# A change to a kernel

A Trainium2 kernel in Tile. Each change is traced through the code before it is run; then its result is given, and at the end why.

## The inputs

The reference program's inputs, by name, type and shape:

~~~text
x: float32 [4, 256, 256]
ctx_2048: float32 [4, 64, 256]
itok_BxS_0_1023: int32 [4, 256]
L0_xattn_ln_w: float32 [256]
L0_xattn_ln_b: float32 [256]
L0_xattn_wq: float32 [2048, 256]
L0_xattn_wq_scale: float32 []
L0_xattn_q_in_scale: float32 [256]
L0_xattn_wqx: float32 [2048, 256]
L0_xattn_wqx_scale: float32 []
L0_xattn_qx_in_scale: float32 [256]
L0_xattn_wk: float32 [1024, 256]
L0_xattn_wk_scale: float32 []
L0_xattn_k_in_scale: float32 [256]
L0_xattn_wv: float32 [1024, 256]
L0_xattn_wv_scale: float32 []
L0_xattn_v_in_scale: float32 [256]
L0_xattn_w_kv_x: float32 [2048, 256]
L0_xattn_qln_w: float32 [128]
L0_xattn_qln_b: float32 [128]
L0_xattn_kln_w: float32 [128]
L0_xattn_kln_b: float32 [128]
L0_xattn_qxln_w: float32 [128]
L0_xattn_qxln_b: float32 [128]
L0_xattn_kxln_w: float32 [128]
L0_xattn_kxln_b: float32 [128]
L0_xattn_wproj: float32 [256, 4096]
L0_xattn_proj_w_scale: float32 []
L0_xattn_proj_in_scale: float32 []
L0_xattn_proj_smooth: float32 [4096]
L0_ffn_gate_weight: float32 [32, 256]
L0_ffn_gate_up_proj: float32 [32, 192, 256]
L0_ffn_down_proj: float32 [32, 256, 96]
L0_ffn_similarity: float32 [32, 32]
L1_xattn_W_kvc: float32 [256, 64]
L1_xattn_W_dq: float32 [256, 96]
L1_xattn_W_uq: float32 [96, 2048]
L1_xattn_W_qr: float32 [96, 1024]
L1_xattn_W_uk: float32 [64, 2048]
L1_xattn_W_kr: float32 [64, 64]
L1_xattn_W_uv: float32 [64, 2048]
L1_xattn_W_o: float32 [2048, 256]
L1_ffn_wq_gate: int32 [704, 256]
L1_ffn_s_gate: float32 [704]
L1_ffn_wq_up: int32 [704, 256]
L1_ffn_s_up: float32 [704]
L1_ffn_wq_down: int32 [256, 704]
L1_ffn_s_down: float32 [256]
~~~

## The kernel

This version passes the check below. Parts that the changes do not touch are left out, as marked.

~~~python
import math
from contextlib import ExitStack
import concourse.bass as bass
from concourse import mybir
from concourse.masks import make_identity
F32 = mybir.dt.float32
F32R = mybir.dt.float32r
BF16 = mybir.dt.bfloat16
U16 = mybir.dt.uint16
U32 = mybir.dt.uint32
I32 = mybir.dt.int32
AF = mybir.ActivationFunctionType
ALU = mybir.AluOpType
AX = mybir.AxisListType
PSUM, DRAM = bass.MemoryType.PSUM, bass.MemoryType.DRAM
P = 128
B, S, H = 4, 256, 256
SC = 64
NT = B * S // P
KC = H // P
EPS = 1e-5
NH, D = 16, 128
FP8_MAX = 448.0
NE, TOPK, NSEL, DFF = 32, 8, 4, 96
CAP = 256
SPARE = B * S * NSEL
EW = 2
THRESHOLD = 0.5
KVC, QC, R = 64, 96, 64
LOOKBACK = 8
NEG = -1e30
HID = 704
HC = (HID + P - 1) // P
COLS = {}
_at = 0
for _name, _n in (
    ("ln_w", 2), ("ln_b", 2), ("in_scale", 8),
    ("qln_w", 1), ("qln_b", 1), ("kln_w", 1), ("kln_b", 1),
    ("qxln_w", 1), ("qxln_b", 1), ("kxln_w", 1), ("kxln_b", 1),
    ("smooth", 32), ("s_gate", HC), ("s_up", HC),
    ("ws", 4), ("proj_in", 1), ("proj_w", 1),
):
# ... lines 43 to 49 stand in the diff
    "Pq0": 23827, "Pk0": 23743, "Pv0": 24145, "Px0": 23806, "Bq0": 24006, "Bk0": 23809, "Bx0": 23993, "V0": 24396,
    "H0": 24012, "WA0": 24312, "WB0": 24475, "NA0": 24319, "NB0": 24479, "Nq00": 24618, "Tq00": 25056, "Nq01": 24538,
    "Tq01": 24938, "Nq02": 24482, "Tq02": 24878, "Nq03": 24613, "Tq03": 25043, "Eq0": 25305, "Nk00": 24404,
    "Tk00": 24676, "Nk01": 24476, "Tk01": 24720, "Ek0": 24889, "Nx00": 24495, "Tx00": 24987, "Nx01": 24528,
    "Tx01": 24747, "Nx02": 24526, "Tx02": 24935, "Nx03": 24517, "Tx03": 25030, "Ex0": 25045, "Pq1": 24704,
    "Pk1": 24697, "Pv1": 24696, "Px1": 24676, "Bq1": 24836, "Bk1": 24831, "Bx1": 24751, "V1": 24990, "H1": 24868,
    "WA1": 24950, "WB1": 24923, "NA1": 25052, "NB1": 24999, "Nq10": 25131, "Tq10": 25643, "Nq11": 25140,
    "Tq11": 25674, "Nq12": 25158, "Tq12": 25693, "Nq13": 25166, "Tq13": 25850, "Eq1": 26000, "Nk10": 25139,
    "Tk10": 25617, "Nk11": 25132, "Tk11": 25418, "Ek1": 25723, "Nx10": 25130, "Tx10": 25440, "Nx11": 25121,
    "Tx11": 25508, "Nx12": 25112, "Tx12": 25445, "Nx13": 25117, "Tx13": 25332, "Ex1": 25657, "S00": 26970,
    "M00": 27025, "E000": 27144, "E001": 27142, "S01": 26813, "M01": 26922, "E010": 27114, "E011": 27121, "R0": 27644,
    "Z000": 27905, "Z001": 27797, "W00": 28048, "C00": 28332, "Z010": 28103, "Z011": 28452, "W01": 28838,
    "C01": 29029, "G0": 29401, "K00": 29621, "K01": 29613, "S10": 27958, "M10": 28050, "E100": 28540, "E101": 28304,
    "S11": 27652, "M11": 27921, "E110": 28064, "E111": 28073, "R1": 29331, "Z100": 29785, "Z101": 29775, "W10": 30260,
    "C10": 30269, "Z110": 29904, "Z111": 29400, "W11": 30071, "C11": 30218, "G1": 30750, "K10": 31001, "K11": 30961,
    "X0": 25869, "X1": 26216, "XM": 26391, "XS": 26439, "XE": 27016, "XA": 27342, "XR": 27735, "XZ": 28316,
    "Xt": 28581, "XC": 28896, "Xg": 29612, "L00": 30063, "L01": 30212, "L10": 29976, "L11": 30164, "Ra0": 31135,
    "Rb0": 31251, "Rc0": 31267, "Rd0": 31426, "RS0": 31460, "Ra1": 30327, "Rb1": 30443, "Rc1": 30474, "Rd1": 31059,
    "RS1": 31306, "Oc0": 31844, "Oc1": 31850, "Oo0": 31940, "Oo1": 31941, "Y": 32213, "HQa0": 20968, "HQb0": 21428,
    "HQa1": 21623, "HQb1": 21947, "HKa0": 21542, "HKb0": 22196, "HKa1": 21729, "HKb1": 22152, "HVa0": 23449,
    "HVb0": 24601, "HVa1": 23427, "HVb1": 25180, "HXa0": 23082, "HXb0": 23531, "HXa1": 23614, "HXb1": 24701,
    "HOa0": 26949, "HOb0": 28085, "HOa1": 28217, "HOb1": 28809, "HOa2": 27463, "HOb2": 29699, "HOa3": 27076,
    "HOb3": 28431, "HOa4": 30015, "HOb4": 30222, "HOa5": 29679, "HOb5": 30566, "HOa6": 26951, "HOb6": 27840,
    "HOa7": 27146, "HOb7": 27575, "LB00": -24553, "LA00": -19160, "LE00": 12108, "LP00": 14587, "LN00": 19113,
    "LB10": 19722, "LA10": 19798, "LE10": 20448, "LP10": 20825, "LN10": 21283, "LT0": 21549, "LB01": -3213,
    "LA01": 5204, "LE01": 15675, "LP01": 18382, "LN01": 19177, "LB11": 19717, "LA11": 19770, "LE11": 19814,
    "LP11": 20337, "LN11": 20728, "LT1": 21575, "QA00": 21892, "QA01": 21989, "QA02": 21883, "QA03": 21853,
    "Qa0": 22606, "Qb0": 22850, "Qc0": 23781, "Qd0": 23963, "QS0": 24388, "QA10": 20814, "QA11": 20805, "QA12": 20810,
    "QA13": 20955, "Qa1": 21398, "Qb1": 21570, "Qc1": 21938, "Qd1": 22034, "QS1": 22278, "CK": 23366, "CB": 23486,
    "CH": 23506, "CW": 23558, "CM": 23743, "CN0": 24040, "CT0": 24271, "CN1": 24179, "CT1": 24735, "CN2": 24024,
    "CT2": 24783, "CN3": 24109, "CT3": 24655, "CE": 24963, "CV0": 20550, "CC0": 20789, "CV1": 17767, "CC1": 18033,
}
SHIFT = [
    [-6971, -5059, -2667, -290, 4019, 6394, 8326, 10675, 15028, 17396, 21781, 24118, 28454, 30820, 35189, 37511],
    [-2297, -1723, -949, -830, 390, 11384, 6171, -14452, -18768, -7536, -25729, -37717, -10582, -11648, -25039, -47801],
    [-2369, -1414, -1118, -830, 16700, 12309, -21856, -3743, -7138, -1443, -471, -18193, -8189, -26890, -33267, -20539],
    [142, -216, 472, -28, -14103, -16224, -25338, -31989, -40093, -52437, -51072, -48659, -53558, -43320, -57364, -46810],
    [-2105, -4420, 6958, 12409, -824, 6003, -13139, 13828, -665, 4357, -1616, 3322, -797, -16202, 6900, -508],
    [1117, 10090, -4940, 3388, -2505, 19537, -1912, -13631, -2053, 7255, 3077, -20013, 2616, -11252, -14542, -19376],
    [-1609, 2662, -2239, 13606, 1325, -8654, 16063, 1657, 1543, 10352, -7576, -7731, 1487, -339, 15214, -15514],
    [-8873, 2004, -12427, -5080, 737, 5537, 11427, 17497, -365, -2659, -2596, 358, -1105, 404, 22674, -1601],
    [-3175, 28132, -13875, -12986, -1690, 15726, -5159, -4940, -1522, -5549, 25554, 18167, -1660, -3034, -16517, -13017],
    [-1589, 2448, 6251, -22345, -1534, -368, 8588, 1244, -2452, 24050, 15944, 5141, -1463, -26684, -3450, -6455],
    [-1693, -4596, -3952, -1461, 712, 11719, -11756, 19942, 805, -11416, 9057, 17668, 810, 2291, 4757, -8331],
]
def build(tc, ctx, t, out):
    nc = tc.nc
    const = ctx.enter_context(tc.tile_pool(name="const", bufs=1))
    small = ctx.enter_context(tc.tile_pool(name="small", bufs=3))
    ln = ctx.enter_context(tc.tile_pool(name="ln", bufs=2))
    psum = ctx.enter_context(tc.tile_pool(name="psum", bufs=8, space=PSUM))
    def bank(name):
        return psum.tile([P, 512], F32, tag="bank", name=name)
    xs = const.tile([P, NT, H], F32, name="xs")
    cols = const.tile([P, NCOL], F32, name="cols")
    ctxT = const.tile([P, KC, B * SC], F32, name="ctxT")
    def col(name, i=0, rows=P):
        at = COLS[name][0] + i
        return cols[:rows, at : at + 1]
    ident = const.tile([P, P], F32, name="ident")
    make_identity(nc, ident[:])
    mhalf = const.tile([P, 16], F32, name="mhalf")
    nc.gpsimd.memset(mhalf[:], -0.5)
    gateT = const.tile([P, KC, NE], F32, name="gateT")
    simb = const.tile([P, P], F32, name="simb")
    def load_router():
        nc.sync.dma_start(gateT[:], t["gateT"].rearrange("(k p) n -> p k n", p=P))
        nc.gpsimd.memset(simb[:], 0.0)
        for j in range(NSEL):
            nc.sync.dma_start(simb[j * NE : (j + 1) * NE, j * NE : (j + 1) * NE], t["sim"])
    route = ctx.enter_context(tc.tile_pool(name="route", bufs=1))
    tv = route.tile([P, NT, TOPK], F32, name="tv")
    ti = route.tile([P, NT, TOPK], U32, name="ti")
    tif = route.tile([P, NT, TOPK], F32, name="tif")
    member = route.tile([P, NT, NE], BF16, name="member")
    spot = route.tile([P, NT, NSEL], F32, name="spot")
    room = route.tile([P, NT, NSEL], F32, name="room")
    to = route.tile([P, NT, NSEL], F32, name="to")
    goal = route.tile([P, NT, NSEL], I32, name="goal")
    slot = route.tile([P, NT, NSEL], I32, name="slot")
# ... lines 130 to 133 left out
    before = route.tile([P, P], BF16, name="before")
# ... lines 135 to 146 left out
        nc.vector.tensor_scalar(base[:], iota[:], float(CAP // P), None, ALU.mult)
    dram = ctx.enter_context(tc.tile_pool(name="dram", bufs=1, space=DRAM))
    rows_in = dram.tile([NE * CAP + SPARE, H], F32, name="rows_in")
    rows_out = dram.tile([NE * CAP, H], F32, name="rows_out")
    zeros = const.tile([P, H], F32, name="zeros")
    nc.gpsimd.memset(zeros[:], 0.0)
    def clear_rows(i, n=4):
        step = NE * CAP // P // n
        nc.sync.dma_start(
            rows_in[: NE * CAP, :].rearrange("(i p r) d -> i p r d", i=n, r=step)[i],
            zeros[:].unsqueeze(1).to_broadcast([P, step, H]),
        )
    def rstd_of(dst, var, name):
        n = var.shape[-1]
        ve = small.tile([P, n], F32, tag="ve", name=f"ve_{name}")
        nc.vector.tensor_scalar(ve[:], var, EPS, None, ALU.add)
        nc.gpsimd.tensor_tensor(dst, ve[:], mhalf[:, :n], ALU.pow)
    def layer_norm(dst, src, name):
        st = small.tile([P, 6], F32, tag="ln_st", name=f"ln_st_{name}")
        nc.vector.bn_stats(st[:], src)
        mv = small.tile([P, 2], F32, tag="ln_mv", name=f"ln_mv_{name}")
        nc.vector.bn_aggr(mv[:], st[:])
        rs = small.tile([P, 1], F32, tag="ln_rs", name=f"ln_rs_{name}")
        rstd_of(rs[:], mv[:, 1:2], name)
        nc.vector.tensor_scalar(dst, src, mv[:, 0:1], rs[:], ALU.subtract, ALU.mult)
    def transposed_rows(dst, name, pairs=range(NT // 2), rows=None):
        for m in pairs:
            ps = bank(f"ps_{name}_{m}")
            psv = ps[:].rearrange("p (n k s) -> p n k s", n=2, k=KC)
            for i in range(2):
                n = 2 * m + i
                xn = ln.tile([P, H], F32, tag="xn", name=f"xn_{name}_{n}")[:] if rows is None else rows[:, n, :]
                layer_norm(xn, xs[:, n, :], f"{name}_{n}")
                for k in range(KC):
                    nc.tensor.transpose(psv[:, i, k, :], xn[:, k * P : (k + 1) * P], ident[:])
            dv = dst[:, :, 2 * m * P : (2 * m + 2) * P].rearrange("p k (n s) -> p n k s", n=2)
            for i in range(2):
                if i == 0:
                    nc.vector.tensor_copy(dv[:, i], psv[:, i])
                else:
                    nc.scalar.copy(dv[:, i], psv[:, i])
    def fp8_round(pool, dst, yb, shape, name):
        nc.vector.tensor_scalar(yb, yb, FP8_MAX, -FP8_MAX, ALU.min, ALU.max)
        cb = pool.tile([P, *shape], BF16, tag="fp8_c", bufs=2, name=f"fp8_c_{name}")
        nc.vector.tensor_scalar(cb[:].bitcast(U16), yb.bitcast(U16), 0x7F80, None, ALU.bitwise_and)
        nc.vector.tensor_scalar(cb[:], cb[:], 2.0**-6, 1.5 * 2.0**4, ALU.max, ALU.mult)
        nc.vector.tensor_tensor(yb, yb, cb[:], ALU.add)
        nc.gpsimd.tensor_tensor(dst, yb, cb[:], ALU.subtract)
    def softmax_rows(dst, src, scale, name):
        mx = small.tile([P, 8], F32, tag="sr_mx", name=f"sr_mx_{name}")
        nc.vector.tensor_reduce(mx[:], src, AX.X, ALU.max)
        nc.vector.tensor_tensor(dst, src, mx[:].unsqueeze(2).to_broadcast([P, 8, SC]), ALU.subtract)
        nc.scalar.activation(dst, dst, AF.Exp, scale=scale)
        sm = small.tile([P, 8], F32, tag="sr_sm", name=f"sr_sm_{name}")
        nc.vector.tensor_reduce(sm[:], dst, AX.X, ALU.add)
        nc.vector.reciprocal(sm[:], sm[:])
        nc.gpsimd.tensor_tensor(dst, dst, sm[:].unsqueeze(2).to_broadcast([P, 8, SC]), ALU.mult)
    order = ExitStack()
    order.enter_context(tc.manual_schedule())
    moe = ctx.enter_context(ExitStack())
    by_batch = moe.enter_context(tc.tile_pool(name="batch", bufs=B))
    xq = [by_batch.tile([P, 4, KC, S], F32R, tag="batch", name=f"xq_{b}") for b in range(B)]
    one = moe.enter_context(tc.tile_pool(name="l0one", bufs=1))
    class Route:
        def __init__(self, b):
            self.b, self.name = b, f"{b}"
            self.n = slice(2 * b, 2 * b + 2)
            self.tile, self.banks = {}, {}
            self.kept = None
        def piece(self, j):
            if self.kept is None:
                self.kept = by_batch.tile([P, 4, KC, S], F32, tag="batch", name=f"kept_{self.name}")
            return self.kept[:, j]
        def xn(self, i):
            return self.piece(0)[:, i, :]
        def xT(self):
            return self.piece(1)
        def oh(self):
            return self.piece(2).rearrange("p i (k e) -> p i k e", k=TOPK)
        def pr(self):
# ... lines 227 to 233 stand in the diff
                self.banks[name] = bank(f"ps_{name}_{self.name}")
            return self.banks[name]
        def stats(self, i):
            nc.vector.bn_stats(self.get("st", [P, 2, 6])[:, i, :], xs[:, 2 * self.b + i, :])
        def mean(self, i):
            nc.vector.bn_aggr(self.get("mv", [P, 2, 2])[:, i, :], self.get("st", [P, 2, 6])[:, i, :])
        def eps(self):
            nc.vector.tensor_scalar(self.get("ve", [P, 2])[:], self.get("mv", [P, 2, 2])[:, :, 1], EPS, None, ALU.add)
        def power(self):
            nc.gpsimd.tensor_tensor(self.get("rs", [P, 2])[:], self.get("ve", [P, 2])[:], mhalf[:, :2], ALU.pow)
        def norm(self, i):
            nc.vector.tensor_scalar(
                self.xn(i), xs[:, 2 * self.b + i, :], self.get("mv", [P, 2, 2])[:, i, 0:1],
                self.get("rs", [P, 2])[:, i : i + 1], ALU.subtract, ALU.mult,
            )
        def turn(self):
            ps = self.bank("m")[:].rearrange("p (k i s) -> p k i s", k=KC, i=2)
            for i in range(2):
                for k in range(KC):
                    nc.tensor.transpose(ps[:, k, i, :], self.xn(i)[:, k * P : (k + 1) * P], ident[:])
        def turned(self):
            nc.scalar.copy(self.xT(), self.bank("m")[:].rearrange("p (k s) -> p k s", k=KC))
        def logits(self):
            lg = self.bank("router")
            for i in range(2):
                for k in range(KC):
                    nc.tensor.matmul(
                        lg[:, i * NE : (i + 1) * NE], self.xT()[:, k, i * P : (i + 1) * P], gateT[:, k, :],
                        start=(k == 0), stop=(k == KC - 1),
                    )
        def largest(self):
            lg = self.bank("router")[:, : 2 * NE].rearrange("p (i e) -> p i e", i=2)
            m = self.get("m", [P, 2])
            nc.vector.tensor_reduce(m[:], lg, AX.X, ALU.max)
            nc.vector.tensor_tensor(self.pr(), lg, m[:].unsqueeze(2).to_broadcast([P, 2, NE]), ALU.subtract)
        def exponential(self):
            nc.scalar.activation(self.pr(), self.pr(), AF.Exp)
        def softmax(self):
            m = self.get("m", [P, 2])
            nc.vector.tensor_reduce(m[:], self.pr(), AX.X, ALU.add)
            nc.vector.reciprocal(m[:], m[:])
            nc.vector.tensor_tensor(self.pr(), self.pr(), m[:].unsqueeze(2).to_broadcast([P, 2, NE]), ALU.mult)
        def choose(self, i):
            n = 2 * self.b + i
            nc.vector.max(tv[:, n, :], self.pr()[:, i, :])
            nc.vector.max_index(ti[:, n, :], tv[:, n, :], self.pr()[:, i, :])
        def choices(self):
            nc.vector.tensor_copy(tif[:, self.n, :], ti[:, self.n, :])
            for i in range(2):
                nc.vector.tensor_tensor(
                    self.oh()[:, i], tif[:, 2 * self.b + i, :].unsqueeze(2).to_broadcast([P, TOPK, NE]),
                    iota[:].unsqueeze(1).to_broadcast([P, TOPK, NE]), ALU.is_equal,
                )
        def members(self):
            with nc.allow_low_precision("zeros and ones"):
                nc.vector.tensor_reduce(
                    member[:, self.n, :], self.oh()[:, :, :NSEL, :].rearrange("p i k e -> p i e k"), AX.X, ALU.add
                )
        def ranks(self):
            rk = self.bank("rank")
            mv = member[:].rearrange("p n e -> p (n e)")
            both = rk[:, : 2 * NE]
            lo, hi = 2 * self.b * NE, (2 * self.b + 1) * NE
            nc.tensor.matmul(both, before[:], mv[:, lo : lo + 2 * NE], start=True, stop=False)
            nc.tensor.matmul(rk[:, NE : 2 * NE], onesb[:], mv[:, lo:hi], start=False, stop=False)
            for n in range(2 * self.b):
                nc.tensor.matmul(
                    both.rearrange("p (i e) -> p i e", i=2), onesb[:],
                    member[:, n, :].unsqueeze(1).to_broadcast([P, 2, NE]), start=False, stop=False,
                )
            nc.tensor.matmul(
                both.rearrange("p (i e) -> p i e", i=2), onesb[:], base[:].unsqueeze(1).to_broadcast([P, 2, NE]),
                start=False, stop=True,
            )
        def places(self):
            rk = self.bank("rank")[:, : 2 * NE].rearrange("p (i e) -> p i e", i=2)
            mine = self.piece(3)[:, :, NE : NE + NSEL * NE].rearrange("p i (k e) -> p i k e", k=NSEL)
            nc.vector.tensor_tensor(
                mine, self.oh()[:, :, :NSEL, :], rk.unsqueeze(2).to_broadcast([P, 2, NSEL, NE]), ALU.mult
            )
# ... lines 314 to 346 left out
    with ExitStack() as l0:
# ... lines 348 to 356 left out
        def load_raw(c, name, wide, eng):
            w = wraw.tile([P, KC, wide], F32, tag=f"raw{wide}", name=f"{name}_{c}")
# ... lines 359 to 363 left out
        def load_context(c, eng=nc.sync):
            for name in ("wvx", "wkx"):
                w = wraw.tile([P, KC, 256], F32, tag="rawx", name=f"{name}_{c}")
                eng.dma_start(w[:], t[name][:, c * 256 : (c + 1) * 256].rearrange("(k p) n -> p k n", p=P))
                raws[c, name] = w
        def load_output(c):
            for j in range(2):
                w = wraw.tile([P, 4, H], F32, tag="raw512", name=f"wp_{c}_{j}")
# ... lines 372 to 418 left out
        PROJ = {"q": (0, "wq", 512), "x": (1, "wqx", 512), "k": (2, "wk", 256), "v": (3, "wv", 256)}
        def high(c, m, k):
            j, name, wide = PROJ[m]
            if (c, m) not in w:
                w[c, m] = wpool.tile([P, KC, 2, wide], F32R, tag=name, name=f"{name}2_{c}")
# ... lines 424 to 467 left out
        class Unit:
            tiles = {}
            def __init__(self, u):
                self.c, self.b = divmod(u, B)
                self.u, self.name = u, f"{u // B}_{u % B}"
                self.norm = {}
            def tile(self, pool, tag, shape, dtype=F32, bufs=None, name=None, key=None):
                key = (key or self.u, name or tag)
                bufs = 16 if tag.startswith("ln_") else bufs
                if key not in self.tiles:
                    self.tiles[key] = pool.tile(shape, dtype, tag=tag, bufs=bufs, name=f"{name or tag}_{self.name}")
                return self.tiles[key]
# ... lines 480 to 491 left out
            def ln_power(self, r, i):
                ve, rs = (self.tile(tiny, n, [P, 1], name=f"{n}_{r}{i}") for n in ("ln_ve", "ln_rs"))
# ... lines 494 to 505 left out
            def fp8(self, name, shape):
                return self.tile(quant, "fp8_y", [P, *shape], BF16, bufs=3, name=name)
# ... lines 508 to 551 left out
            def project(self, m, i):
                b = self.b
                tok = slice(i * P, (i + 1) * P)
                j, _, wide = PROJ[m]
                ps = self.bank(f"p{m}_{i}" if wide == 512 else f"pkv_{i}")
# ... lines 557 to 564 left out
            def sums(self, m, i):
                st = self.tile(tiny, "st", [P, 10, 6], name=f"st_{i}")
                at, nh = self.AT[m]
                ps = self.bank(f"pkv_{i}" if m == "k" else f"p{m}_{i}")
# ... lines 569 to 573 left out
            def stats(self, i):
                self.norm[i] = head_stats(self.tile(tiny, "st", [P, 10, 6], name=f"st_{i}"), 10, f"{self.name}_{i}")
# ... lines 576 to 606 left out
            def four(self, name, g):
                return self.tile(tiny, name, [P, 4], name=f"{name}_{g}")
# ... lines 609 to 713 left out
            def parts(self):
# ... lines 715 to 747 left out
                for i in range(2):
# ... lines 749 to 757 left out
                    for m, (at, nh) in self.AT.items():
                        for h in range(nh):
                            d[f"N{m}{i}{h}"] = (0, lambda m, i, h, at: self.normed(
                                self.bank(f"pkv_{i}" if m == "k" else f"p{m}_{i}"), f"{m}{i}", h, self.norm[i], at), m, i, h, at)
# ... lines 762 to 789 left out
        line, chosen = [], []
        for u in range(4 * B):
# ... lines 792 to 796 left out
            if u >= 3 * B:
                for m, (behind, *call) in enumerate(routes[u - 3 * B].parts()):
                    chosen.append((100 * (behind + WAIT[u - 3 * B]), u, f"route{m:02d}", call))
        line += [(done + behind, *x) for behind, *x in chosen]
        line.sort(key=lambda x: x[:3])
        later = [x for x in line if x[0] > done]
        line = [x for x in line if x[0] <= done]
        followed = {}
        for at, (_, u, name, _) in enumerate(line):
# ... lines 806 to 814 left out
        for (group, c), (at, load, which) in followed.items():
# ... lines 816 to 824 left out
        for at, (_, u, name, (f, *args)) in enumerate(line):
# ... lines 826 to 838 left out
    def load(pool, name, shape, dtype=F32):
        a = pool.tile(shape, dtype, name=f"w_{name}")
        src = t[name]
        if len(shape) == 3:
# ... lines 843 to 846 left out
    with moe as l0:
        wts = l0.enter_context(tc.tile_pool(name="moew", bufs=3, side="right", reuse_waits="tile"))
# ... lines 849 to 907 left out
        def value_fold(m, uvo):
            for b in range(B):
                ps = bank(f"ps_vo_{m}_{b}")
# ... lines 911 to 946 left out
        for _, _, _, (f, *args) in sorted(later, key=lambda x: x[:3]):
# ... lines 948 to 960 left out
                "gu": wts.tile([P, EW, 2, KC, DFF], F32, tag="gu", name=f"wgu_{g}"),
# ... lines 962 to 1030 left out
            some = work.tile([P, 1], F32, name="some", bufs=1)
# ... lines 1032 to 1057 left out
                    nc.tensor.matmul(dst, w["gu"][:, j, m, k, :], x[:, k], start=(k == 0), stop=(k == KC - 1))
# ... lines 1059 to 1103 left out
        with tc.If(nc.values_load(isleft[0:1, 0:1], min_val=0, max_val=1,
# ... lines 1105 to 1113 left out
            for e in range(NE):
                if e % EW == 0:
                    w = expert_weights(e // EW)
                for b, r in enumerate(routes):
                    name = f"left_{e}_{b}"
# ... lines 1119 to 1130 left out
    def back(n):
        for j in range(NSEL):
            y = gath.tile([P, H], F32, tag="y", name=f"y_{n}_{j}")
# ... lines 1134 to 1138 left out
    with ExitStack() as l1:
# ... lines 1140 to 1152 left out
        def rotated(b, hg):
            tok = slice(b * S, (b + 1) * S)
            qr = work.tile([P, 2, S], F32, tag="qr", bufs=4, name=f"l1qr_{b}_{hg}")
            qr2 = work.tile([P, 2, S], F32, tag="qr2", name=f"l1qr2_{b}_{hg}")
            for wt, tab, dst in ((w_qr, cos, qr), (w_qrs, sin, qr2)):
                ps = bank(f"ps_qr_{b}_{hg}")
# ... lines 1159 to 1171 left out
        def scores(b, i, hh, qrs):
            mine = slice(i * P, (i + 1) * P)
            sc = bank(f"ps_ls_{b}_{i}_{hh}")
# ... lines 1175 to 1183 left out
            p = work.tile([P, 8, SC], F32, tag="p", bufs=4, name=f"l1p_{b}_{i}_{hh}")
# ... lines 1185 to 1188 left out
            softmax_rows(p[:], p[:], 1.0, f"l1_{b}_{i}_{hh}")
            return p
        def weighted(b, i, ps_):
            y = bank(f"ps_ly_{b}_{i}")
            for hh, p in enumerate(ps_):
                pt = bank(f"ps_lt_{b}_{i}_{hh}")
# ... lines 1195 to 1198 left out
                pT = work.tile([P, 4, P], F32, tag="pT", bufs=3, name=f"l1pT_{b}_{i}_{hh}")
# ... lines 1200 to 1207 left out
        waiting = []
# ... lines 1209 to 1221 left out
    with ExitStack() as l1:
        one = l1.enter_context(tc.tile_pool(name="ffn1", bufs=1))
        work = l1.enter_context(tc.tile_pool(name="ffn", bufs=2))
        def less_zero_point(name, shape):
            qi = late.tile(shape, I32, name=f"i_{name}")
            wf = one.tile(shape, F32, name=f"w_{name}")
            rows = t[name].shape[0]
# ... lines 1229 to 1243 left out
        for half in range(2):
# ... lines 1245 to 1247 left out
            for c in range(HC):
                m = min(P, HID - c * P)
                pg, pu = bank(f"ps_fg_{half}_{c}"), bank(f"ps_fu_{half}_{c}")
# ... lines 1251 to 1272 left out
def _layout(inputs):
# ... lines 1274 to 1277 left out
    def pieces(v):
        n = -(-v.size // P)
        padded = np.zeros(n * P, v.dtype)
# ... lines 1281 to 1298 left out
    def halves_swapped(w):
        n = w.shape[-1] // R
        return np.ascontiguousarray(w.reshape(-1, n, 2, R // 2)[:, :, ::-1, :]).reshape(w.shape)
    half = R // 2
    inv = (np.float32(1.0) / np.float32(10000.0) ** (np.arange(half, dtype=np.float32) / np.float32(half))).astype(np.float32)
    ang = (np.arange(S, dtype=np.float32)[:, None] * inv).astype(np.float32)
# ... lines 1305 to 1307 left out
    uvT2 = np.zeros((NH, D, 2, KVC), uvT.dtype)
# ... lines 1309 to 1332 left out
def program(inputs):
# ... lines 1334 to 1338 left out
    t = {
        k[3:]: nc.dram_tensor(k, a.shape, mybir.dt.from_np(a.dtype), kind="ExternalInput").ap()
# ... lines 1341 to 1351 left out
~~~

## The check

Each version is built for the chip and then run in the instruction-level simulator with its race detector on. The run must end, and the outputs must be finite and agree with the reference within bounds. A version can fail by a data race, a semaphore race, a deadlock, NaN or inf, wrong values, a read of memory that it has not written, or a refusal by the build. The simulator fills memory that was never written with NaN and refuses most reads of bytes that still belong to an earlier tile. Tile gives a tile its slot at its first write; tiles of one tag take their slots in the order in which the code first writes them, while other ready work may be reordered; a deadlock over slots is found when the kernel is built.

## Change 1, to the kernel above

~~~diff
--- before.py
+++ after.py
@@ -43,7 +43,7 @@
     COLS[_name] = (_at, _n)
     _at += _n
 NCOL = _at
-WAIT = [-8, -4, 0, 2]
+WAIT = [0, 0.5, 1, 1.5]
 LAG = [1.6, 1.6, 1.6, 1.6]
 SPREAD = 150
 PLACE = {
@@ -227,7 +227,7 @@
             return self.piece(3)[:, :, :NE]
         def get(self, tag, shape, dtype=F32):
             if tag not in self.tile:
-                self.tile[tag] = small.tile(shape, dtype, tag="rt_" + tag, bufs=2, name=f"rt_{tag}_{self.name}")
+                self.tile[tag] = small.tile(shape, dtype, tag="rt_" + tag, bufs=B, name=f"rt_{tag}_{self.name}")
             return self.tile[tag]
         def bank(self, name):
             if name not in self.banks:
~~~

### Trace

1. Hunk 1: `WAIT` goes from `[-8, -4, 0, 2]` to `[0, 0.5, 1, 1.5]`. It feeds only `100 * (behind + WAIT[u - 3 * B])`, so it moves route pieces in code order. These pieces touch `xs`, the `kept` tiles (tag `batch`), tag `bank` in PSUM, `member`, `tv`, `ti`, `tif`, and the `rt_` tags. Hunk 2: `get` gives each `rt_` tag `bufs=B`, that is 4 instead of 2.

2. Order inside one route. All pieces of a route shift by one constant, and ties sort by `u` and then `route{m:02d}`. The relative order of norm, turn, turned, logits, largest and so on is therefore what `parts()` gives. A constant shift leaves every write-before-read pair within a route alone.

3. Order between routes. Does `ranks` of batch b read an unwritten `member`? It reads `member[:, n, :]` for n below 2b, plus its own two tiles. Batch 3 reads n = 0..5, written by `members` of routes 0, 1 and 2. If `members` stands at behind X and `ranks` at Y >= X, the writes stand at 100X, 100(X+0.5) and 100(X+1), and the read at 100(Y+1.5). For batch 1 the write is at 100X and the read at 100(Y+0.5). `WAIT` still ascends, so each read follows its writers in code; Tile then supplies the waits. Nothing unwritten is read.

4. Small tiles. Can four routes deadlock over `rt_st`, `rt_mv`, `rt_ve`, `rt_rs` or `rt_m`? With offsets of 50 units, all four routes can be open together. Each route caches one tile per tag in `self.tile`, so there are four tiles per tag in total: `rt_m_0` to `rt_m_3`. Four slots take four tiles with no reuse. `m` serves both `largest` and `softmax`, and its slot is never asked for by another route. Two slots could have been short under this interleaving, but the second hunk supplies one for each.

5. Space. The visible shapes are [P,2,6] at 48 bytes and [P,2,2] and [P,2] at 16 and 8 bytes per partition. Two more slots of each cost at most a few hundred bytes with padding. The pool total is left out, so the sum cannot be formed; the growth is small.

6. Tag `batch`, 4 slots. Four `xq` tiles fill it, and the four `kept` tiles take their slots. Could `kept_0` wait for an `xq` whose last reader stands later? Its old shift was -800 and its new shift is 0, so it is first written later in code than before. `kept_1` moves from -400 to 50. `kept_2` moves from 0 to 100. `kept_3` alone moves earlier, from 200 to 150. It is added to `done`, past the main line if its first `behind` is nonnegative. The `behind` values are left out. Even so, `kept_2` formerly stood at offset 0, earlier than the new 150 of `kept_3`; the `xq` readers belong to projections of the main line. The printed lines show no reader of `xq` after it.

7. PSUM. The pool has eight slots of [P,512] F32, one bank each. Route 0 takes `m` at `turn`, last read in `turned`; `router` from `logits` to `largest`; `rank` from `ranks` to `places`, whose further readers may be hidden. A route in its middle phase holds mostly one bank. Four routes together hold about four, and eight if two overlap in each. Attention banks belong to the line up to `done`. With route 0 moved from -8 to 0, fewer route banks compete with attention than before. Eight slots meet that demand, and no visible piece holds all three banks at once.

8. Split of the line. `later` takes entries above `done`, and `line` takes the rest. More route 0 and 1 pieces now run from `for _, _, _, (f, *args) in sorted(later` instead of inside `l0`. Do they use a pool that has closed? The printed methods use `small`, `by_batch`, `route`, `psum` and `const`. `by_batch` sits in `moe`, re-entered by `with moe as l0`, so it remains open. Route 3, with its old +2, already placed its pieces there through the same methods. `value_fold` uses banks too, but whether its uses stand before the later loop is not printed. Lines 806 to 814, 816 to 824, 826 to 838 and 911 to 946 are left out.

9. Bank zeroing. In `ranks`, one `start=True` covers columns 0..63 and the following matmuls use `start=False`. The Trainium skill says that a first-flag matmul clears the bits of its bank and quadrants. Every route has its own bank, so the interleaving cannot clear another route's sums.

10. Weighing. No printed line yields an unordered access or a slot cycle. The riskiest new access is the simultaneous use of `rt_` tiles by four routes, closed by `bufs=B`. Next is `ranks` reading earlier members, closed by the ascending `WAIT`. Residual risk lies in the hidden `behind` values and bank lifetimes. The forecast is a pass.

Verdict before the run: it passes the check (chance of passing: 77 in 100).

### Result

The version passed the check.

## Why change 1 passed

A near version deadlocked:

~~~text
DeadlockException: Deadlock detected!
Tile rt_mv_2_6001 (needed by I-6002, InstBNStatsAggregate from kernel.py::239) is waiting for a slot of tag 'rt_mv' of pool 'small' (bufs=2); all of that tag's slots are held by rt_mv_0_5978, rt_mv_1_5986.
Tile wgu_3_6587 (needed by I-6589, InstDMACopy from kernel.py::965) is waiting for a slot of tag 'gu' of pool 'moew' (bufs=3); all of that tag's slots are held by wgu_0_6457, wgu_1_6487, wgu_2_6537.
Tile wd_3_6588 (needed by I-6590, InstDMACopy from kernel.py::968) is waiting for a slot of tag 'd' of pool 'moew' (bufs=3); all of that tag's slots are held by wd_0_6458, wd_1_6488, wd_2_6538.
[cut]
~~~

From that version to this one:

~~~diff
--- before.py
+++ after.py
@@ -228,5 +228,5 @@
         def get(self, tag, shape, dtype=F32):
             if tag not in self.tile:
-                self.tile[tag] = small.tile(shape, dtype, tag="rt_" + tag, bufs=2, name=f"rt_{tag}_{self.name}")
+                self.tile[tag] = small.tile(shape, dtype, tag="rt_" + tag, bufs=B, name=f"rt_{tag}_{self.name}")
             return self.tile[tag]
         def bank(self, name):
~~~

`get` caches one tile per tag in each route: `if tag not in self.tile:`. Four routes therefore create `rt_mv_0` to `rt_mv_3`, and `bufs=B` gives that tag four slots, so none is reused.

The tag that the near version's message names is `rt_mv`. In the printed lines its tile is first written by `nc.vector.bn_aggr(self.get("mv", [P, 2, 2])[:, i, :], ...)` and last read in `norm`. `WAIT = [0, 0.5, 1, 1.5]` sets route 2 only 100 units behind route 0, where the old values set it 800 behind.

The near version differs only in `bufs=2`. Its message names `InstBNStatsAggregate`, which needs `rt_mv_2`, while `rt_mv_0` and `rt_mv_1` hold both slots. Under `tc.manual_schedule()`, route 2's `mean` likely stands on the Vector queue before the `norm` that would free `rt_mv_0`. The `gu` and `d` waits are likely consequences. The `behind` values that would prove this order are not printed. The deciding rule, that a tile takes a slot at its first write and waits while all slots are held, comes from the check's text and the message.

The trace in hindsight. The forecast was right. Step 4 decided it: four tiles per tag, four slots, and two slots possibly short, which the near run confirms for `mv`.

The recounts hold: 48, 16 and 8 bytes; `member` tiles 0 to 5 for batch 3; columns 0 to 63 in `ranks`.

Steps 6 and 7 rested on left-out lines: the `behind` values, the readers of `xq` and the bank lifetimes. Step 8 left open whether uses of `value_fold` "stand before the later loop"; no printed line shows them. The pass settles the doubts of slots, banks, space and closed pools for this check; it settles nothing on a chip.

To carry over. When a change moves pipelined units closer together in a manual schedule, count for each tag how many units have passed their first write before the oldest unit's last read, and compare that with `bufs`.
